# A change to a kernel

A Trainium2 kernel in Tile. Each change is traced through the code before it is run; then its result is given, and at the end why.

## The kernel

This version passes the check below.

~~~python
from contextlib import ExitStack
import concourse.bass as bass
import concourse.tile as tile
from concourse import mybir
from concourse.bass import ts
from concourse.masks import make_identity
from concourse._compat import with_exitstack
F32 = mybir.dt.float32
F32R = mybir.dt.float32r
BF16 = mybir.dt.bfloat16
I32 = mybir.dt.int32
AF = mybir.ActivationFunctionType
ALU = mybir.AluOpType
AX = mybir.AxisListType
PSUM = bass.MemoryType.PSUM
P = 128
EPS = 1e-5
NEG = -1e30
HD = 8
HB = 32
SHIFT = 96
EB = 256
@with_exitstack
def attn_moe_kernel(
    ctx: ExitStack,
    tc: tile.TileContext,
    x: bass.AP,
    wq: bass.AP,
    wk: bass.AP,
    wv: bass.AP,
    wo: bass.AP,
    b_out: bass.AP,
    wr: bass.AP,
    shared: bass.AP,
    routed: bass.AP,
    rope: bass.AP,
    out: bass.AP,
):
    nc = tc.nc
    B, T, D = x.shape
    KC = D // P
    TT = T // P
    NT = B * TT
    NH = D // HD
    NSEL = routed.shape[0] // P
    WR = routed.shape[1]
    I = WR // 3 // KC
    IC = I // P
    WS = shared.shape[1]
    IS = WS // 3 // KC
    ISC = IS // P
    G = 4
    NKV = NH // G
    NK = NKV * HD
    NC = NKV // G
    J = 3
    NS = -(-NKV // J)
    KR = SHIFT + 2 * J
    QSCALE = HD**-0.5
    FT = 4
    NTOK = NT * P
    ET = EB // P
    RW = 4
    NBLK = (2 * NTOK - NSEL) // EB + NSEL
    const = ctx.enter_context(tc.tile_pool(name="const", bufs=1))
    keep = ctx.enter_context(tc.tile_pool(name="keep", bufs=1))
    dram = ctx.enter_context(
        tc.tile_pool(name="dram", bufs=1, space=bass.MemoryType.DRAM)
    )
    small = ctx.enter_context(tc.tile_pool(name="small", bufs=4))
    shared_pool = ctx.enter_context(tc.tile_pool(name="shared", bufs=1))
    ps_mm = ctx.enter_context(tc.tile_pool(name="ps_mm", bufs=5, space=PSUM))
    ps_tp = ctx.enter_context(tc.tile_pool(name="ps_tp", bufs=2, space=PSUM))
    ps_av = ctx.enter_context(tc.tile_pool(name="ps_av", bufs=1, space=PSUM))
    early = ExitStack()
    aconst = early.enter_context(tc.tile_pool(name="aconst", bufs=1))
    work = early.enter_context(tc.tile_pool(name="work", bufs=2))
    xs = keep.tile([P, NT, D], F32, name="xs")
    records = keep.tile([P, NT, 2, RW], I32, name="records")
    rows = dram.tile([NTOK, D], F32, name="rows")
    slots = dram.tile([NSEL * NTOK, RW], I32, name="slots")
    results = dram.tile([2 * NTOK + P, D], F32, name="results")
    shared_out = dram.tile([NTOK, D], F32, name="shared_out")
    ident = const.tile([P, P], F32, name="ident")
    make_identity(nc, ident)
    def load_x(b):
        nc.sync.dma_start(
            out=xs[:, ts(b, TT), :], in_=x[b].rearrange("(t p) d -> p t d", p=P)
        )
    load_x(0)
    wqkv = aconst.tile([P, KC, D + 2 * NK], F32, name="wqkv")
    for w, lo, n in ((wq, 0, D), (wk, D, NK), (wv, D + NK, NK)):
        nc.scalar.dma_start(
            out=wqkv[:, :, lo : lo + n], in_=w.rearrange("(k p) n -> p k n", p=P)
        )
    ropes = aconst.tile([P, 2, TT, HD], F32, name="ropes")
    nc.scalar.dma_start(out=ropes, in_=rope)
    for b in range(1, B):
        load_x(b)
    wo_sb = aconst.tile([P, KC, D], F32, name="wo_sb")
    nc.scalar.dma_start(out=wo_sb, in_=wo.rearrange("(k p) n -> p k n", p=P))
    bias = aconst.tile([P, D], F32, name="bias")
    nc.scalar.dma_start(out=bias, in_=b_out.partition_broadcast(P))
    wr_sb = const.tile([P, KC, NSEL], F32, name="wr_sb")
    nc.scalar.dma_start(out=wr_sb, in_=wr)
    mask = aconst.tile([P, P], BF16, name="mask")
    nc.gpsimd.memset(mask, 0.0)
    nc.gpsimd.affine_select(
        out=mask,
        in_=mask,
        pattern=[[-1, P]],
        compare_op=ALU.is_ge,
        fill=NEG,
        base=0,
        channel_multiplier=1,
    )
    ident_b = aconst.tile([P, P], BF16, name="ident_b")
    nc.vector.tensor_copy(ident_b, ident)
    ident_r = aconst.tile([P, P], F32R, name="ident_r")
    nc.vector.tensor_copy(ident_r, ident)
    order = const.tile([P, NSEL], F32, name="order")
    for e in range(NSEL):
        nc.gpsimd.memset(order[:, e : e + 1], float(NSEL - e))
    ones = const.tile([P, P], BF16, name="ones")
    before = const.tile([P, P], BF16, name="before")
    nc.gpsimd.memset(ones, 1.0)
    nc.gpsimd.affine_select(
        out=before,
        in_=ones,
        pattern=[[1, P]],
        compare_op=ALU.is_gt,
        fill=0.0,
        base=0,
        channel_multiplier=-1,
    )
    upto = const.tile([P, NSEL, NSEL], F32, name="upto")
    nc.gpsimd.memset(upto, 1.0)
    nc.gpsimd.affine_select(
        out=upto,
        in_=upto,
        pattern=[[1, NSEL], [-1, NSEL]],
        compare_op=ALU.is_ge,
        fill=0.0,
        base=0,
        channel_multiplier=0,
    )
    def counter(name, n, step, by_partition=0):
        i = const.tile([P, n], I32, name=f"{name}_i")
        nc.gpsimd.iota(i, pattern=[[step, n]], base=0, channel_multiplier=by_partition)
        f = const.tile([P, n], F32, name=name)
        nc.vector.tensor_copy(f, i)
        return f
    region0 = counter("region0", NSEL, NTOK)
    fills = counter("fills", NTOK // EB, EB)
    blocks = counter("blocks", NBLK, 1)
    cum = const.tile([P, NT + 1, NSEL], BF16, name="cum")
    nc.vector.memset(cum[:, 0, :], 0.0)
    place1 = aconst.tile([P, J, 1], F32, name="place1")
    nc.gpsimd.memset(place1[SHIFT:P], 1.0)
    for sign, base in ((1, 0), (-1, 1)):
        nc.gpsimd.affine_select(
            out=place1[SHIFT:P],
            in_=place1[SHIFT:P],
            pattern=[[-2 * sign, J], [0, 1]],
            compare_op=ALU.is_ge,
            fill=0.0,
            base=base,
            channel_multiplier=sign,
        )
    qAs, ksts, v_aug = [], [], []
    for i in range(3):
        t = aconst.tile([P, NS * G, T], F32R, name=f"qA_{i}")
        nc.vector.memset(t[:, (NS - 1) * G :, :].bitcast(F32), 0.0)
        qAs.append(t)
        t = aconst.tile([P, NKV, T], F32R, name=f"kst_{i}")
        nc.vector.memset(t[0:SHIFT].bitcast(F32), 0.0)
        for k0 in range(0, NKV, J):
            n = min(J, NKV - k0)
            nc.scalar.copy(
                t[SHIFT:P, k0 : k0 + n, :], place1[SHIFT:P, 0:n, :].to_broadcast([P - SHIFT, n, T])
            )
        ksts.append(t)
    for i in range(3 * TT):
        t = aconst.tile([P, NKV, 32], F32, name=f"v_aug{i}")
        nc.gpsimd.memset(t, 0.0)
        nc.gpsimd.memset(t[:, :, HD : HD + 1], 1.0)
        v_aug.append(t)
    half = const.tile([P, FT], F32, name="half")
    nc.gpsimd.memset(half, -0.5)
    ws_sb = const.tile([P, WS], F32, name="ws_sb")
    per = NSEL * NTOK // P
    unused = aconst.tile([P, per, RW], I32, name="unused")
    nc.gpsimd.memset(unused, 0)
    nc.gpsimd.iota(
        unused[:, :, 1], pattern=[[0, per]], base=2 * NTOK, channel_multiplier=1
    )
    nc.gpsimd.memset(records, 0)
    nc.gpsimd.iota(
        records[:, :, :, 0], pattern=[[P, NT], [0, 2]], base=0, channel_multiplier=1
    )
    nc.gpsimd.iota(
        records[:, :, :, 1], pattern=[[2, NT], [1, 2]], base=0, channel_multiplier=2 * NT
    )
    def moments(mv, i, src):
        st = small.tile([P, 6], F32, tag="st", name="st")
        nc.vector.bn_stats(st, src)
        nc.vector.bn_aggr(mv[:, i, :], st)
    def rstd(mv, n):
        r = small.tile([P, n], F32, tag=f"rstd{n}", name="r")
        nc.gpsimd.tensor_scalar(r, mv[:, :, 1], EPS, None, ALU.add)
        nc.gpsimd.tensor_tensor(r, r, half[:, 0:n], ALU.pow)
        return r
    def normed(dst, src, mv, r, i):
        nc.vector.tensor_scalar(
            dst, src, mv[:, i, 0:1], r[:, i : i + 1], ALU.subtract, ALU.mult
        )
    timeline = []
    def at(when, step, *args):
        timeline.append((when, len(timeline), step, args))
    held = {}
    def clear_slots():
        nc.scalar.dma_start(out=slots.rearrange("(p r) c -> p r c", p=P), in_=unused)
    def load_shared():
        nc.scalar.dma_start(out=ws_sb, in_=shared)
    def norm1(b):
        mv = small.tile([P, TT, 2], F32, tag="mv1", name=f"mv1_{b}", bufs=2)
        for tt in range(TT):
            moments(mv, tt, xs[:, b * TT + tt, :])
        r = rstd(mv, TT)
        for tt in range(TT):
            xn = work.tile([P, D], F32, tag="xn", name=f"xn{b}_{tt}")
            normed(xn, xs[:, b * TT + tt, :], mv, r, tt)
            held["xn", b, tt] = xn
    def transposed(b, tt):
        xn = held.pop(("xn", b, tt))
        pt = ps_tp.tile([P, KC, P], F32, tag="tp", name=f"pxn{b}_{tt}")
        for k in range(KC):
            nc.tensor.transpose(pt[:, k, :], xn[:, ts(k, P)], ident)
        xnT = work.tile([P, KC, P], F32, tag="xnT", name=f"xnT{b}_{tt}", bufs=1)
        nc.scalar.copy(xnT, pt)
        held["xnT", b, tt] = xnT
    NHK = (D + NK) // HD
    H2 = HD // 2
    def project(b, tt):
        xnT = held.pop(("xnT", b, tt))
        pq = ps_tp.tile([P, D + 2 * NK], F32, tag="tp", name=f"pq{b}_{tt}")
        for k in range(KC):
            nc.tensor.matmul(
                pq,
                lhsT=xnT[:, k, :],
                rhs=wqkv[:, k, :],
                start=(k == 0),
                stop=(k == KC - 1),
            )
        nc.scalar.copy(
            v_aug[b % 3 * TT + tt][:, :, 0:HD],
            pq[:, D + NK :].rearrange("p (h d) -> p h d", d=HD),
        )
        heads = pq[:, 0 : D + NK].rearrange("p (h d) -> p h d", d=HD)
        ra = work.tile([P, NHK, HD], F32, tag="ra", name=f"ra{b}_{tt}", bufs=1)
        rb = work.tile([P, NHK, HD], F32, tag="rb", name=f"rb{b}_{tt}", bufs=1)
        cos, sin = ropes[:, 0, tt, :], ropes[:, 1, tt, :]
        nc.vector.tensor_tensor(
            ra, heads, cos.unsqueeze(1).to_broadcast([P, NHK, HD]), ALU.mult
        )
        for to, of in ((0, H2), (H2, 0)):
            nc.vector.tensor_tensor(
                rb[:, :, to : to + H2],
                heads[:, :, of : of + H2],
                sin[:, to : to + H2].unsqueeze(1).to_broadcast([P, NHK, H2]),
                ALU.mult,
            )
        full = work.tile([P, NHK, HD], F32, tag="full", name=f"full{b}_{tt}")
        nc.gpsimd.tensor_tensor(full, ra, rb, ALU.add)
        qs = work.tile([P, NS * G, J * HB], F32R, tag="qs", name=f"qs{b}_{tt}", bufs=1)
        ks = work.tile([P, NKV * HB], F32R, tag="ks", name=f"ks{b}_{tt}")
        held["qs", b, tt] = full, qs, ks
    def split(b, tt, i):
        full, qs, ks = held["qs", b, tt]
        if i == 0:
            to = ks.rearrange("p (h b a d) -> p h b a d", b=2, a=2, d=HD)
            of = full[:, NH:, :].unsqueeze(2).to_broadcast([P, NKV, 2, HD])
            pairs = [(to[:, :, :, 0, :], to[:, :, :, 1, :], of)]
        else:
            c, b2 = divmod(i - 1, 2)
            n = heads_in(c)
            to = qs[:, ts(c, G), 0 : n * HB].rearrange(
                "p g (j a b d) -> p j g a b d", a=2, b=2, d=HD
            )
            of = full[:, c * J * G : (c * J + n) * G, :].rearrange(
                "p (j g) d -> p j g d", g=G
            )
            pairs = [(to[:, :, :, 0, b2, :], to[:, :, :, 1, b2, :], of)]
        for low, high, of in pairs:
            nc.gpsimd.tensor_copy(high, of)
            nc.gpsimd.tensor_tensor(low, of, high, ALU.subtract)
    def heads_in(c):
        return min(J, NKV - c * J)
    def keysT(b, tt):
        ks = held["qs", b, tt][2]
        if tt == 0:
            held["kA", b] = work.tile(
                [SHIFT, NS, T], F32R, tag="kA", name=f"kA{b}", bufs=1
            )
        kA = held["kA", b]
        pt = ps_tp.tile([P, NS, P], F32, tag="tp", name=f"pkT{b}_{tt}")
        for c in range(NS):
            n = heads_in(c) * HB
            nc.tensor.matmul(
                pt[0:n, c, :],
                lhsT=ks[:, c * SHIFT : c * SHIFT + n],
                rhs=ident_r,
                start=True,
                stop=True,
            )
        whole = NKV // J
        nc.vector.tensor_copy(kA[:, 0:whole, ts(tt, P)], pt[0:SHIFT, 0:whole, :])
        if whole < NS:
            nc.vector.tensor_copy(kA[0:n, whole, ts(tt, P)], pt[0:n, whole, :])
    def keys_apart(b):
        kA, kst = held.pop(("kA", b)), ksts[b % 3]
        for j in range(J):
            n = len(range(j, NKV, J))
            part = slice(HB * j, HB * j + HB)
            nc.sync.dma_start(
                out=kst[part, j:NKV:J, :].bitcast(F32), in_=kA[part, 0:n, :].bitcast(F32)
            )
    def queriesT(b, tt, c):
        qs = held["qs", b, tt][1]
        n = heads_in(c) * HB
        pt = ps_tp.tile([P, G, P], F32, tag="tp", name=f"pqT{b}_{tt}_{c}")
        for g in range(G):
            nc.tensor.matmul(
                pt[0:n, g, :],
                lhsT=qs[:, c * G + g, 0:n],
                rhs=ident_r,
                start=True,
                stop=True,
            )
        nc.scalar.copy(qAs[b % 3][0:n, ts(c, G), ts(tt, P)], pt[0:n])
    def maxima_of(b, tt):
        width = (tt + 1) * P
        for c in range(NS):
            per = min(512 // width, heads_in(c))
            for k0 in range(0, heads_in(c), per):
                nk = min(per, heads_in(c) - k0)
                ng = 512 // (nk * width)
                for g0 in range(0, G, ng):
                    yield c, c * J + k0, nk, g0, ng
    def maxima(b, tt, c, k0, nk, g0, ng):
        qA, kst = qAs[b % 3], ksts[b % 3]
        if ("nmx", b, tt) not in held:
            held["nmx", b, tt] = small.tile(
                [P, NKV, G], F32, tag="nmx", name=f"nmx{b}_{tt}", bufs=2
            )
        nmx = held["nmx", b, tt]
        width = (tt + 1) * P
        sc = ps_mm.tile([P, ng, nk, width], F32, tag="mm", name="sc")
        for g in range(ng):
            nc.tensor.matmul(
                sc[:, g, :, :],
                lhsT=qA[0:SHIFT, c * G + g0 + g, ts(tt, P)],
                rhs=kst[0:SHIFT, k0 : k0 + nk, 0:width],
                start=True,
                stop=False,
            )
            nc.tensor.matmul(
                sc[:, g, :, width - P :],
                lhsT=ident_b,
                rhs=mask.unsqueeze(1).to_broadcast([P, nk, P]),
                start=False,
                stop=True,
            )
        nc.vector.tensor_reduce(
            nmx[:, k0 : k0 + nk, g0 : g0 + ng].rearrange("p k g -> p g k"),
            sc,
            AX.X,
            ALU.max,
            negate=True,
        )
    def split_shift(b, tt):
        nmx = held.pop(("nmx", b, tt))
        nhl = small.tile([P, NKV, 2, G], F32R, tag="nhl", name=f"nhl{b}_{tt}", bufs=2)
        nc.vector.tensor_copy(nhl[:, :, 1, :], nmx)
        nc.vector.tensor_tensor(nhl[:, :, 0, :], nmx, nhl[:, :, 1, :], ALU.subtract)
        held["nhl", b, tt] = nhl
    def shiftT(b, tt):
        nhl = held.pop(("nhl", b, tt))
        pm = ps_tp.tile([2 * NH, P], F32, tag="tp", name=f"pm{b}_{tt}")
        nc.tensor.matmul(
            pm,
            lhsT=nhl.rearrange("p k a g -> p (k a g)"),
            rhs=ident_r,
            start=True,
            stop=True,
        )
        nm = work.tile([2 * NH, P], F32R, tag="nm", name=f"nm{b}_{tt}")
        nc.vector.tensor_copy(nm, pm)
        for c in range(NS):
            n = 2 * heads_in(c)
            lo = c * J * 2 * G
            nc.sync.dma_start(
                out=qAs[b % 3][SHIFT : SHIFT + n, ts(c, G), ts(tt, P)].bitcast(F32),
                in_=nm[lo : lo + n * G, :].bitcast(F32),
            )
    def weights_of(b, kv, s, t):
        sc = ps_mm.tile([P, G, P], F32, tag="mm", name="scT")
        nc.tensor.matmul(
            sc,
            lhsT=ksts[b % 3][0:KR, kv, ts(s, P)],
            rhs=qAs[b % 3][0:KR, ts(kv // J, G), ts(t, P)],
            start=True,
            stop=True,
        )
        e = work.tile([P, G, P], F32, tag="ex", name="ex", bufs=EX)
        nc.scalar.activation(e, sc, AF.Exp, scale=QSCALE)
        if s == t:
            nc.gpsimd.affine_select(
                out=e,
                in_=e,
                pattern=[[0, G], [1, P]],
                compare_op=ALU.is_ge,
                fill=0.0,
                base=0,
                channel_multiplier=-1,
            )
        held["ex", b, kv, s, t] = e
    def values(b, c, s, t):
        if s == 0:
            held["av", b, c, t] = ps_av.tile([P, 512], F32, tag="av", name=f"av{b}_{c}_{t}")
        av = held["av", b, c, t]
        for j in range(G):
            e = held.pop(("ex", b, c * G + j, s, t))
            nc.tensor.matmul(
                av[32 * j : 32 * j + 32, :],
                lhsT=v_aug[b % 3 * TT + s][:, c * G + j, :],
                rhs=e.rearrange("p g t -> p (g t)"),
                start=(s == 0),
                stop=(s == t),
            )
        if s == t:
            avs = work.tile([P, 512], F32, tag="avs", name="avs")
            nc.vector.tensor_copy(avs, held.pop(("av", b, c, t)))
            held["avs", b, c, t] = avs
    def softmaxed(b, c, t):
        avs = held.pop(("avs", b, c, t))
        if c == 0:
            held["cx", b, t] = work.tile([P, D], F32, tag="cx", name=f"cx{b}_{t}", bufs=4)
        cx = held["cx", b, t]
        pt = ps_tp.tile([P, G, G, 32], F32, tag="tp", name="pav")
        for g in range(G):
            nc.tensor.transpose(
                pt[:, g, :, :].rearrange("p j r -> p (j r)"), avs[:, ts(g, P)], ident
            )
        rs = small.tile([P, G, G], F32, tag="rs", name="rs")
        nc.vector.reciprocal(
            rs, pt[:, :, :, HD : HD + 1].rearrange("p g j x -> p g (j x)")
        )
        nc.vector.tensor_tensor(
            cx[:, ts(c, P)].rearrange("p (j g d) -> p g j d", j=G, g=G),
            pt[:, :, :, 0:HD],
            rs.unsqueeze(3).to_broadcast([P, G, G, HD]),
            ALU.mult,
        )
    def contextT(b, t):
        cx = held.pop(("cx", b, t))
        pt = ps_tp.tile([P, KC, P], F32, tag="tp", name=f"pcx{b}_{t}")
        for k in range(KC):
            nc.tensor.transpose(pt[:, k, :], cx[:, ts(k, P)], ident)
        cxT = work.tile([P, KC, P], F32, tag="cxT", name=f"cxT{b}_{t}")
        nc.scalar.copy(cxT, pt)
        held["cxT", b, t] = cxT
    def projected(b, t):
        cxT = held.pop(("cxT", b, t))
        py = ps_tp.tile([P, D], F32, tag="tp", name=f"py{b}_{t}")
        for k in range(KC):
            nc.tensor.matmul(
                py,
                lhsT=cxT[:, k, :],
                rhs=wo_sb[:, k, :],
                start=(k == 0),
                stop=(k == KC - 1),
            )
        if t == 0:
            held["y", b] = (
                work.tile([P, TT, D], F32, tag="y", name=f"y{b}", bufs=1),
                small.tile([P, TT, 2], F32, tag="mvy", name=f"mvy{b}", bufs=2),
            )
        y, mvy = held["y", b]
        nc.vector.tensor_tensor(y[:, t, :], py, bias, ALU.add)
        moments(mvy, t, y[:, t, :])
    def norm_y(g):
        y, mvy = held["y", g]
        r = rstd(mvy, TT)
        for i in range(TT):
            normed(y[:, i, :], y[:, i, :], mvy, r, i)
    def residual(g, i):
        y, n = held["y", g][0], g * TT + i
        nc.gpsimd.tensor_tensor(xs[:, n, :], xs[:, n, :], y[:, i, :], ALU.add)
    def norm2(g):
        del held["y", g]
        mv2 = small.tile([P, TT, 2], F32, tag="mv2", name=f"mv2_{g}", bufs=2)
        for i in range(TT):
            moments(mv2, i, xs[:, g * TT + i, :])
        r = rstd(mv2, TT)
        xn = shared_pool.tile([P, TT, D], F32, tag="x2n", name=f"x2n{g}")
        for i in range(TT):
            normed(xn[:, i, :], xs[:, g * TT + i, :], mv2, r, i)
        held["x2n", g] = xn
        nc.sync.dma_start(
            out=rows[g * T : (g + 1) * T, :].rearrange("(t p) d -> p t d", p=P), in_=xn
        )
    def tokensT(g, i):
        if i == 0:
            held["x2T", g] = shared_pool.tile(
                [P, KC, T], F32, tag="x2T", name=f"x2T{g}", bufs=3
            )
        pt = ps_tp.tile([P, KC, P], F32, tag="tp", name=f"px2{g}_{i}")
        for k in range(KC):
            nc.tensor.transpose(pt[:, k, :], held["x2n", g][:, i, ts(k, P)], ident)
        nc.scalar.copy(held["x2T", g][:, :, ts(i, P)], pt)
    def sel(name, n=NSEL):
        return small.tile([P, TT, n] if n else [P, TT], F32, tag=name, name=name, bufs=2)
    def wide(a):
        return a.unsqueeze(2).to_broadcast([P, TT, NSEL])
    def logits(g):
        pl = ps_tp.tile([P, TT, NSEL], F32, tag="tp", name=f"pl{g}")
        for i in range(TT):
            for k in range(KC):
                nc.tensor.matmul(
                    pl[:, i, :],
                    lhsT=held["x2T", g][:, k, ts(i, P)],
                    rhs=wr_sb[:, k, :],
                    start=(k == 0),
                    stop=(k == KC - 1),
                )
        s = sel("s")
        nc.scalar.activation(s, pl, AF.Exp, scale=-1.0)
        held["s", g] = s
    def best(s, k):
        m, eq, pr, hot = sel(f"m{k}", 0), sel("eq"), sel("pr", 0), sel(f"hot{k}")
        nc.vector.tensor_reduce(m, s, AX.X, ALU.max)
        nc.vector.tensor_tensor(eq, s, wide(m), ALU.is_equal)
        nc.vector.tensor_tensor(
            eq, eq, order.unsqueeze(1).to_broadcast([P, TT, NSEL]), ALU.mult
        )
        nc.vector.tensor_reduce(pr, eq, AX.X, ALU.max)
        nc.vector.tensor_tensor(hot, eq, wide(pr), ALU.is_equal)
        return m, hot
    def choose(g):
        s = held.pop(("s", g))
        nc.vector.tensor_scalar_add(s, s, 1.0)
        nc.vector.reciprocal(s, s)
        m1, hot1 = best(s, 1)
        nc.vector.scalar_tensor_tensor(s, hot1, -2.0, s, ALU.mult, ALU.add)
        m2, hot2 = best(s, 2)
        chosen = small.tile([P, TT, NSEL], BF16, tag="chosen", name="chosen", bufs=2)
        nc.vector.tensor_tensor(chosen, hot1, hot2, ALU.add)
        for i in range(TT):
            n = g * TT + i
            nc.vector.tensor_tensor(
                cum[:, n + 1, :], cum[:, n, :], chosen[:, i, :], ALU.add
            )
        held["hot", g] = hot1, hot2, chosen
        den = sel("den", 0)
        nc.vector.tensor_tensor(den, m1, m2, ALU.add)
        nc.vector.reciprocal(den, den)
        for k, m in enumerate((m1, m2)):
            weight = sel(f"weight{k}", 0)
            nc.vector.tensor_tensor(weight, m, den, ALU.mult)
            held["weight", g, k] = weight
    def places(g):
        hot1, hot2, chosen = held.pop(("hot", g))
        place = ps_tp.tile([P, TT, NSEL], F32, tag="tp", name=f"place{g}")
        for i in range(TT):
            n = g * TT + i
            nc.tensor.matmul(
                place[:, i, :], lhsT=before, rhs=chosen[:, i, :], start=True, stop=False
            )
            nc.tensor.matmul(
                place[:, i, :], lhsT=ones, rhs=cum[:, n, :], start=False, stop=True
            )
        row = sel("row")
        nc.vector.tensor_tensor(
            row, place, region0.unsqueeze(1).to_broadcast([P, TT, NSEL]), ALU.add
        )
        for k, hot in enumerate((hot1, hot2)):
            to_row = sel("to_row")
            nc.vector.tensor_tensor(to_row, hot, row, ALU.mult)
            to = small.tile([P, TT], I32, tag=f"to{k}", name=f"to{k}", bufs=2)
            row_of = sel("row_of", 0)
            nc.vector.tensor_reduce(row_of, to_row, AX.X, ALU.add)
            nc.vector.tensor_copy(to, row_of)
            held["to", g, k] = to
    def scatter(g, i):
        n = g * TT + i
        for k in range(2):
            record = records[:, n, k, :]
            nc.gpsimd.tensor_copy(
                record[:, 2:3].bitcast(F32), held["weight", g, k][:, i : i + 1]
            )
            put = nc.gpsimd.indirect_dma_start(
                out=slots,
                out_offset=bass.IndirectOffsetOnAxis(
                    ap=held["to", g, k][:, i : i + 1], axis=0
                ),
                in_=record,
                in_offset=None,
            )
            tc.declare_no_dep(put.ins, group="slots", reason="slots differ")
            tc.add_to_no_dep_group("slots", put.ins)
    def parts(w, ic):
        n = ic * P * KC
        gate, up = (
            w[:, lo : lo + n].rearrange("p (k i) -> p k i", k=KC) for lo in (0, n)
        )
        return gate, up, w[:, 2 * n :].rearrange("p (i d) -> p i d", d=D)
    def gate_up(w, ic, i, xT):
        gate, up, _ = parts(w, ic)
        gu = ps_mm.tile([P, 2, EB], F32, tag="mm", name="gu")
        for half, m in enumerate((gate, up)):
            for k in range(KC):
                nc.tensor.matmul(
                    gu[:, half, :],
                    lhsT=m[:, k, ts(i, P)],
                    rhs=xT[:, k, :],
                    start=(k == 0),
                    stop=(k == KC - 1),
                )
        return gu
    def down(w, ic, act, t):
        po = ps_mm.tile([P, D], F32, tag="mm", name="po")
        d = parts(w, ic)[2]
        for k in range(ic):
            nc.tensor.matmul(
                po,
                lhsT=act[:, k, ts(t, P)],
                rhs=d[:, k, :],
                start=(k == 0),
                stop=(k == ic - 1),
            )
        return po
    def shared_gate_up(b, i):
        if i == 0:
            held["act", b] = shared_pool.tile([P, ISC, T], F32, tag="sact", name=f"sact{b}")
        x2T = held["x2T", b]
        gu = gate_up(ws_sb, ISC, i, x2T)
        th = shared_pool.tile([P, T], F32, tag="th", name="th", bufs=2)
        nc.scalar.activation(th, gu[:, 0, :], AF.Tanh, scale=0.5)
        nc.vector.scalar_tensor_tensor(th, th, 1.0, gu[:, 0, :], ALU.add, ALU.mult)
        nc.vector.scalar_tensor_tensor(
            held["act", b][:, i, :], th, 0.5, gu[:, 1, :], ALU.mult, ALU.mult
        )
    def shared_down(b, t):
        po = down(ws_sb, ISC, held["act", b], t)
        if b == B - 1:
            nc.vector.tensor_copy(acc[:, b * TT + t, :], po)
            return
        ya = shared_pool.tile([P, D], F32, tag="ya", name=f"ya{b}_{t}", bufs=2)
        nc.vector.tensor_copy(ya, po)
        by_tile = shared_out.rearrange("(p n) d -> p n d", n=NT)
        nc.sync.dma_start(out=by_tile[:, b * TT + t, :], in_=ya)
    def shared_back():
        n = (B - 1) * TT
        nc.scalar.dma_start(
            out=acc[:, 0:n, :],
            in_=shared_out.rearrange("(p n) d -> p n d", n=NT)[:, 0:n, :],
        )
    def block_table():
        pc = ps_tp.tile([P, NSEL], F32, tag="tp", name="pc")
        nc.tensor.matmul(pc, lhsT=ones, rhs=cum[:, NT, :], start=True, stop=True)
        FB = NTOK // EB
        more = const.tile([P, NSEL, FB], F32, name="more")
        nc.vector.tensor_tensor(
            more,
            pc.unsqueeze(2).to_broadcast([P, NSEL, FB]),
            fills.unsqueeze(1).to_broadcast([P, NSEL, FB]),
            ALU.is_gt,
        )
        nb = const.tile([P, NSEL], F32, name="nb")
        nc.vector.tensor_reduce(nb, more, AX.X, ALU.add)
        nbs = nb.unsqueeze(1).to_broadcast([P, NSEL, NSEL])
        run = const.tile([P, NSEL, NSEL], F32, name="run")
        nc.vector.tensor_tensor(run, upto, nbs, ALU.mult)
        end = const.tile([P, NSEL], F32, name="end")
        nc.vector.tensor_reduce(end, run, AX.X, ALU.add)
        final = const.tile([P, 1], F32, name="final")
        nc.vector.tensor_scalar_add(final, end[:, NSEL - 1 : NSEL], -1.0)
        block = const.tile([P, NBLK], F32, name="block")
        nc.vector.tensor_scalar(block, blocks, final, None, ALU.min)
        shape = [P, NBLK, NSEL]
        def by_expert(a):
            return a.unsqueeze(1).to_broadcast(shape)
        def by_block(a):
            return a.unsqueeze(2).to_broadcast(shape)
        def summed(name, a):
            t = const.tile([P, NBLK], F32, name=name)
            nc.vector.tensor_reduce(t, a, AX.X, ALU.add)
            return t
        past = const.tile(shape, F32, name="past")
        nc.vector.tensor_tensor(past, by_expert(end), by_block(block), ALU.is_le)
        expert = summed("expert", past)
        which = const.tile([P, NBLK], I32, name="which")
        nc.vector.tensor_copy(which, expert)
        nc.vector.tensor_tensor(past, past, by_expert(nb), ALU.mult)
        start = summed("start", past)
        nc.vector.tensor_tensor(start, block, start, ALU.subtract)
        nc.vector.tensor_scalar_mul(start, start, float(EB))
        first = const.tile([P, NBLK], I32, name="first")
        nc.vector.scalar_tensor_tensor(
            first, expert, float(NTOK), start, ALU.mult, ALU.add
        )
        return which, first
    def gathered(dst, src, idx):
        nc.gpsimd.indirect_dma_start(
            out=dst,
            out_offset=None,
            in_=src,
            in_offset=bass.IndirectOffsetOnAxis(ap=idx, axis=0),
        )
    def number(engine, a, b, most):
        return engine.value_load(a[0:1, b : b + 1], min_val=0, max_val=most)
    def fetch_weights(b):
        held["w", b] = wpool.tile([P, 1, WR], F32, tag="w", name=f"w{b}")
        e = number(nc.sync, which, b, NSEL - 1)
        nc.sync.dma_start(
            out=held["w", b],
            in_=routed.rearrange("(e p) w -> p e w", p=P)[:, bass.ds(e, 1), :],
        )
    def fetch_records(b):
        held["of", b] = ffn.tile([P, ET, RW], I32, tag="of", name=f"of{b}", bufs=6)
        s = number(nc.gpsimd, first, b, NSEL * NTOK - EB)
        nc.gpsimd.dma_start(
            out=held["of", b],
            in_=slots[bass.ds(s, EB), :].rearrange("(p t) c -> p t c", t=ET),
        )
    def fetch_rows(b):
        held["xg", b] = [
            ffn.tile([P, D], F32, tag="xg", name=f"xg{b}_{t}", bufs=4 * ET)
            for t in range(ET)
        ]
        for t in range(ET):
            gathered(held["xg", b][t], rows, held["of", b][:, t, 0:1])
    def block_gate_up(w, xg, b):
        pt = ps_tp.tile([P, KC, EB], F32, tag="tp", name=f"pxg{b}")
        for t in range(ET):
            for k in range(KC):
                nc.tensor.transpose(pt[:, k, ts(t, P)], xg[t][:, ts(k, P)], ident)
        xgT = ffn.tile([P, KC, EB], F32, tag="xgT", name=f"xgT{b}")
        nc.scalar.copy(xgT, pt)
        act = ffn.tile([P, IC, EB], F32, tag="act", name=f"act{b}")
        for i in range(IC):
            gu = gate_up(w, IC, i, xgT)
            sg = ffn.tile([P, EB], F32, tag="sg", name="sg", bufs=3)
            nc.scalar.activation(sg, gu[:, 0, :], AF.Silu)
            nc.vector.tensor_tensor(act[:, i, :], sg, gu[:, 1, :], ALU.mult)
        return act
    def block_down(w, b, act):
        of = held.pop(("of", b))
        for t in range(ET):
            po = down(w, IC, act, t)
            y = ffn.tile([P, D], F32, tag="yb", name=f"yb{b}_{t}", bufs=4)
            nc.vector.tensor_scalar(y, po, of[:, t, 2:3].bitcast(F32), None, ALU.mult)
            nc.gpsimd.indirect_dma_start(
                out=results,
                out_offset=bass.IndirectOffsetOnAxis(ap=of[:, t, 1:2], axis=0),
                in_=y,
                in_offset=None,
            )
    def fetch_results(g):
        held["ye", g] = ffn.tile([P, FT, 2, D], F32, tag="ye", name=f"ye{g}", bufs=4)
        nc.sync.dma_start(
            out=held["ye", g],
            in_=results[0 : 2 * NTOK, :].rearrange("(p n k) d -> p n k d", n=NT, k=2)[
                :, ts(g, FT), :, :
            ],
        )
    def finish(g, tiles):
        some = slice(tiles[0], tiles[-1] + 1)
        y0, y1 = (held["ye", g][:, some, k, :] for k in range(2))
        lo, n = g * FT + tiles[0], len(tiles)
        a = acc[:, lo : lo + n, :]
        nc.gpsimd.tensor_tensor(y0, y0, y1, ALU.add)
        nc.vector.tensor_tensor(a, a, y0, ALU.add)
        mv3 = small.tile([P, n, 2], F32, tag="mv3", name=f"mv3_{g}", bufs=2)
        for j in range(n):
            moments(mv3, j, a[:, j, :])
        r = rstd(mv3, n)
        mr = small.tile([P, n], F32, tag="mr", name="mr", bufs=2)
        nc.vector.scalar_tensor_tensor(mr, mv3[:, :, 0], -1.0, r, ALU.mult, ALU.mult)
        for j in range(n):
            nc.scalar.activation(
                a[:, j, :], a[:, j, :], AF.Identity, scale=r[:, j : j + 1], bias=mr[:, j : j + 1]
            )
        nc.vector.tensor_tensor(a, a, xs[:, lo : lo + n, :], ALU.add)
        nc.sync.dma_start(
            out=out.rearrange("b (t p) d -> p (b t) d", p=P)[:, lo : lo + n, :], in_=a
        )
    EX = 9
    at(-0.9, clear_slots)
    at(-0.5, load_shared)
    for b in range(B):
        at(b - 1.98, norm1, b)
        for tt in range(TT):
            a = b - 1.95 + 0.45 * tt
            at(a, transposed, b, tt)
            at(a + 0.05, project, b, tt)
            for i in range(1 + 2 * NS):
                at(a + 0.09 + 0.03 * i, split, b, tt, i)
            at(a + 0.16, keysT, b, tt)
            for c in range(NS):
                at(a + 0.22 + 0.06 * c, queriesT, b, tt, c)
        at(b - 1.3, keys_apart, b)
        when = b - 0.98
        for tt in range(TT):
            for m in maxima_of(b, tt):
                at(when, maxima, b, tt, *m)
                when += 0.032
            at(when + 0.001, split_shift, b, tt)
            at(when + 0.03, shiftT, b, tt)
        unit = 0.98 / (NC * 3 * G)
        when = b
        for c in range(NC):
            for t in range(TT):
                for s in range(t + 1):
                    for j in range(G):
                        at(when, weights_of, b, c * G + j, s, t)
                        when += unit
                    at(when + 0.05, values, b, c, s, t)
                at(when + 0.1, softmaxed, b, c, t)
                if c == NC - 1:
                    at(when + 0.15, contextT, b, t)
                    at(when + 0.19, projected, b, t)
        last = b == B - 1
        a = b + (1.175 if last else 1.22)
        at(a, norm_y, b)
        for t in range(TT):
            at(a + 0.02 + 0.01 * t, residual, b, t)
        at(a + 0.07, norm2, b)
        for t in range(TT):
            at(a + 0.12 + 0.02 * t, tokensT, b, t)
        at(a + 0.16, logits, b)
        at(a + 0.2, choose, b)
        at(a + 0.26, places, b)
        for t in range(TT):
            at(a + 0.28 + 0.03 * t, scatter, b, t)
    spans = {b: (b + 1.45, b + 2.45) for b in range(B - 4)}
    spans[B - 4] = B - 2.55, B - 1.4
    spans[B - 3] = B - 1.4, B - 0.1
    spans[B - 2] = B, B + 0.8
    for b, (a, z) in spans.items():
        step = (z - a) / (ISC + 2 * TT)
        for i in range(ISC):
            at(a + step * i, shared_gate_up, b, i)
        for t in range(TT):
            at(a + step * (ISC + 2 * t), shared_down, b, t)
    def free_early():
        nonlocal acc, wpool, ffn
        early.close()
        late = ctx.enter_context(tc.tile_pool(name="late", bufs=1))
        acc = late.tile([P, NT, D], F32, name="acc")
        wpool = ctx.enter_context(tc.tile_pool(name="wpool", bufs=3))
        ffn = ctx.enter_context(tc.tile_pool(name="ffn", bufs=2))
    def make_table():
        nonlocal which, first
        which, first = block_table()
    acc = wpool = ffn = which = first = None
    AHEAD = 2
    at(B + 0.26, free_early)
    at(B + 0.44, make_table)
    at(B + 0.5, fetch_weights, 0)
    at(B + 0.51, fetch_weights, 1)
    for b in range(AHEAD + 1):
        at(B + 0.56 + 0.01 * b, fetch_records, b)
    for b in range(AHEAD):
        at(B + 0.6 + 0.01 * b, fetch_rows, b)
    with tc.manual_schedule():
        for _, _, step, args in sorted(timeline, key=lambda e: e[:2]):
            step(*args)
    pending = None
    for b in range(NBLK):
        if b + AHEAD + 1 < NBLK:
            fetch_records(b + AHEAD + 1)
        if b + AHEAD < NBLK:
            fetch_weights(b + AHEAD)
            fetch_rows(b + AHEAD)
        w = held.pop(("w", b))[:, 0, :]
        act = block_gate_up(w, held["xg", b], b)
        if pending is not None:
            block_down(*pending)
        pending = (w, b, act)
        if b == NBLK // 2:
            shared_back()
    block_down(*pending)
    for i in range(ISC):
        shared_gate_up(B - 1, i)
    for t in range(TT):
        shared_down(B - 1, t)
    NF = NT // FT
    for g in range(NF - 1):
        fetch_results(g)
        finish(g, range(FT))
    fetch_results(NF - 1)
    finish(NF - 1, range(FT - TT))
    finish(NF - 1, range(FT - TT, FT))
def _rope_constants(np, T, dim, theta=10000.0):
    f = np.float32
    inv = (f(1.0) / np.power(f(theta), np.arange(0, dim, 2, dtype=f) / f(dim))).astype(f)
    freqs = np.outer(np.arange(T, dtype=f), inv).astype(f)
    cos, sin = np.cos(freqs), np.sin(freqs)
    both = np.stack([np.concatenate([cos, cos], 1), np.concatenate([-sin, sin], 1)])
    return np.ascontiguousarray(
        both.reshape(2, T // 128, 128, dim).transpose(2, 0, 1, 3).astype(f)
    )
def kernel(**inputs):
    import numpy as np
    import concourse.bacc as bacc
    from concourse.bass_utils import run_bass_kernel_spmd as run
    def given(name):
        return np.asarray(inputs["L0_" + name])
    def rows_inner(w):
        u, o, i = w.shape
        return np.ascontiguousarray(w.reshape(u, o, i // 128, 128).transpose(0, 3, 2, 1))
    x = given("attn_x")
    D = x.shape[2]
    arrays = {"x": x}
    for name in ("Wq", "Wk", "Wv", "Wo", "b_out"):
        arrays[name] = given("attn_" + name)
    arrays["w_router"] = rows_inner(given("ffn_w_router")[None])[0]
    def laid_out(w):
        return rows_inner(w).transpose(1, 0, 2, 3).reshape(128, w.shape[0], -1)
    sg, su, sd = (given("ffn_" + name) for name in ("sg", "su", "sd"))
    one = [w.reshape(1, -1, D) for w in (sg, su)] + [sd.transpose(1, 0, 2).reshape(1, D, -1)]
    arrays["shared"] = np.concatenate([laid_out(w)[:, 0] for w in one], 1)
    three = [laid_out(given("ffn_" + name)) for name in ("wg", "wu", "wd")]
    arrays["routed"] = np.concatenate(three, 2).transpose(1, 0, 2).reshape(-1, three[0].shape[2] * 3)
    arrays["rope"] = _rope_constants(np, x.shape[1], HD)
    nc = bacc.Bacc("TRN2", target_bir_lowering=False, num_devices=1)
    fed, args = {}, []
    for name, a in arrays.items():
        a = np.ascontiguousarray(a)
        fed[f"in_{name}"] = a
        args.append(
            nc.dram_tensor(
                f"in_{name}", a.shape, mybir.dt.from_np(a.dtype), kind="ExternalInput"
            ).ap()
        )
    args.append(nc.dram_tensor("out_0", x.shape, F32, kind="ExternalOutput").ap())
    with tile.TileContext(nc) as tc:
        attn_moe_kernel(tc, *args)
    return run(nc, [fed], core_ids=[0]).results[0]["out_0"]
~~~

## The check

Each version is built for the chip and then run in the instruction-level simulator with its race detector on. The run must end, and the outputs must be finite and agree with the reference within bounds. A version can fail by a data race, a semaphore race, a deadlock, NaN or inf, wrong values, a read of memory that it has not written, or a refusal by the build. The simulator fills memory that was never written with NaN and refuses most reads of bytes that still belong to an earlier tile. Tile gives a tile its slot at its first write; tiles of one tag take their slots in the order in which the code first writes them, while other ready work may be reordered; a deadlock over slots is found when the kernel is built.

## Change 1, to the kernel above

~~~diff
--- before.py
+++ after.py
@@ -62,6 +62,7 @@
     ET = EB // P
     RW = 4
     NBLK = (2 * NTOK - NSEL) // EB + NSEL
+    NMOST = NBLK - NSEL // 2
     const = ctx.enter_context(tc.tile_pool(name="const", bufs=1))
     keep = ctx.enter_context(tc.tile_pool(name="keep", bufs=1))
     dram = ctx.enter_context(
@@ -710,7 +711,9 @@
         nc.vector.scalar_tensor_tensor(
             first, expert, float(NTOK), start, ALU.mult, ALU.add
         )
-        return which, first
+        used = const.tile([P, 1], I32, name="used")
+        nc.vector.tensor_copy(used, end[:, NSEL - 1 : NSEL])
+        return which, first, used
     def gathered(dst, src, idx):
         nc.gpsimd.indirect_dma_start(
             out=dst,
@@ -862,9 +865,9 @@
         wpool = ctx.enter_context(tc.tile_pool(name="wpool", bufs=3))
         ffn = ctx.enter_context(tc.tile_pool(name="ffn", bufs=2))
     def make_table():
-        nonlocal which, first
-        which, first = block_table()
-    acc = wpool = ffn = which = first = None
+        nonlocal which, first, used
+        which, first, used = block_table()
+    acc = wpool = ffn = which = first = used = None
     AHEAD = 2
     at(B + 0.26, free_early)
     at(B + 0.44, make_table)
@@ -877,19 +880,32 @@
     with tc.manual_schedule():
         for _, _, step, args in sorted(timeline, key=lambda e: e[:2]):
             step(*args)
+    def rest_of_blocks(b, used):
+        if b == NBLK:
+            return
+        with tc.If(used > b):
+            fetch_records(b)
+            fetch_weights(b)
+            fetch_rows(b)
+            w = held.pop(("w", b))[:, 0, :]
+            block_down(w, b, block_gate_up(w, held.pop(("xg", b)), b))
+            rest_of_blocks(b + 1, used)
+    rest_of_blocks(
+        NMOST, nc.values_load(used[0:1, 0:1], min_val=0, max_val=NBLK)
+    )
     pending = None
-    for b in range(NBLK):
-        if b + AHEAD + 1 < NBLK:
+    for b in range(NMOST):
+        if b + AHEAD + 1 < NMOST:
             fetch_records(b + AHEAD + 1)
-        if b + AHEAD < NBLK:
+        if b + AHEAD < NMOST:
             fetch_weights(b + AHEAD)
             fetch_rows(b + AHEAD)
         w = held.pop(("w", b))[:, 0, :]
-        act = block_gate_up(w, held["xg", b], b)
+        act = block_gate_up(w, held.pop(("xg", b)), b)
         if pending is not None:
             block_down(*pending)
         pending = (w, b, act)
-        if b == NBLK // 2:
+        if b == NMOST // 2:
             shared_back()
     block_down(*pending)
     for i in range(ISC):
~~~

### Trace

**Step 1. Diff in order.**
- `NMOST = NBLK - NSEL // 2`: a Python constant.
- `block_table` gains a const tile `used` [P, 1] I32, copied from `end[:, NSEL-1:NSEL]`, and returns three values.
- `make_table` and the `None` line gain the name `used`.
- `rest_of_blocks` is new. It nests `tc.If(used > b)` for b = NMOST..NBLK-1. Each level touches tags `of`, `w`, `xg`, `xgT`, `act`, `sg`, `yb`, PSUM tags `tp` and `mm`, and DRAM `slots`, `rows`, `results`. It is called before the main loop with a value from `nc.values_load`.
- The main loop runs to NMOST, `xg` is popped, and `shared_back` moves to NMOST // 2.

**Step 2. Real numbers.** `gate_up` feeds `xT` of width T into a tile of width EB = 256, so T = 256, TT = 2 and ET = 2. B and NSEL come with the inputs and are not printed. For illustration take NTOK = 2048 and NSEL = 8. Then NBLK = 4088 // 256 + 8 = 15 + 8 = 23, NMOST = 19, and the nested levels are b = 19, 20, 21, 22.

**Step 3. Is every needed block computed exactly where it must be?** `nb` counts blocks per expert, `run` is the prefix product with `upto`, and `end[NSEL-1]` is the total. Its largest value is NBLK: that is the worst case over NSEL experts of ceil(count/256) when the counts sum to 2·NTOK. Main blocks 0..18 always run. With a total of 21, level 19 is taken (21 > 19), level 20 is taken (21 > 20), and level 21 is not (21 > 21 is false). Blocks 0..20 are covered. With a total of 17, no level is taken, and main blocks 17 and 18 repeat block 16 through `ALU.min` with `final`. They rewrite the same rows with the same data, and the bounds of nesting match monotone conditions. No block is lost.

**Step 4. Is the number read right?** `used` is the tile written by `tensor_copy` from small exact fp32 integers to I32. `end` is equal on all partitions because `pc` comes from an all-ones `lhsT`, so partition 0 suffices. The range 0..NBLK contains it. The copy is VectorE, SBUF to SBUF, legal for that engine. Its write happens at B + 0.44 inside the manual schedule, ahead of `values_load`, and Tile tracks that read after write. The body of `values_load` is not printed. `tc.If` takes such a runtime comparison.

**Step 5. Python names.** `used` is assigned `None` in the kernel's scope before `make_table` is called, so `nonlocal` binds. The parameter `used` of `rest_of_blocks` shadows it and is passed on in recursion. The argument expression is evaluated after the timeline has run, so it is a tile and not `None`. `fetch_records(b)` for b = 22 reads `first[0:1, 22:23]`. `first` has NBLK columns, so this is in bounds.

**Step 6. Slots at entry to the first If.** The timeline has fetched `w0`, `w1`, records 0..2 and rows 0, 1.
- `w`: 3 slots, 2 held, 1 free.
- `of`: 6 slots, 3 held, 3 free.
- `xg`: 8 slots, 4 held, 4 free.

Level 19 takes one `w`, one `of` and two `xg`. Could level 20 wait for `w0`, which only the later main loop frees? Slots come from a free pool rather than a fixed rotation, so level 20 needs only that `w19` be released. The last accessor of `w19` is the last `down` of level 19, written before `rest_of_blocks(b + 1, used)`.

**Step 7. Does the Python variable `w` keep the slot through the recursion?** It stays alive in the outer frame. A release depends on the tile's accessors, though, and the passing code supports this: it never popped `held["xg", b]`, yet ran 2·NBLK `xg` tiles through 8 slots. A living Python reference therefore does not hold a slot. It also makes the new `pop` of `xg` harmless, since each key is read once. At levels 20, 21 and 22 the one free `w` slot is reused in turn, serial but not circular.

**Step 8. Other tags inside the If.** `xgT` and `act` have 2 slots and none held, since no main block has started. `sg` has 3 and `yb` 4. `mm` has 5 banks and `tp` 2, whose earlier users, the last timeline steps, end without anything from the loop. `tp` wants KC·EB fp32 for `pxg`. D + 2·NK must fit one bank as `pq`, and KC = 2 gives 512 fp32, the same bank as in the old loop.

**Step 9. Order of first writes after the If.** The main loop at b = 0 fetches records 3, weights 2 and rows 2. `w2` takes the slot freed by the conditional tiles, `of3` likewise. Main b = 1 needs a slot for `w3`: `w0` is freed after `block_down` of block 0, which is emitted at b = 1. `fetch_weights(3)` comes earlier in code, but the DMA merely waits while PE continues. `block_down(0)` needs nothing from `w3`. This is the old pattern. Last trips: b = 16 fetches weights 18 and rows 18, and records 18 went at b = 15. At b = 17 and 18 nothing is fetched, and `w17`, `w18` exist. If NSEL differs, NMOST still exceeds AHEAD because the first term is large.

**Step 10. DRAM order.** The conditional `fetch_records` reads `slots` after the scatters. The no-dependency group names only the scatters among themselves, so the read still waits for them. `rows` is complete after `norm2(B-1)`. The scatters in the If write `results`, which `fetch_results` reads at the end. Tile's tracking carries accesses made in the If to later instructions. Repeated blocks write the same `results` rows as an earlier scatter, possibly one from the If (none when used ≤ NMOST, since the If is not taken then; when it is taken, main blocks are all distinct). Padding rows from 2·NTOK up are shared but never read. Scatter against scatter on `results` is tracked as before.

**Step 11. Uninitialised reads.** Rows 0..2·NTOK-1 of `results` are all written when all `used` blocks run, shown in step 3. Tiles allocated in an untaken branch are read only in that branch. `pending` starts after the If. `acc` is filled by `shared_back` at b = 9 and by `shared_down(B-1)`, both before `finish`. `shared_out` was written by spans ending at B + 0.8, inside the timeline.

**Step 12. Rules and space.** The added const tile is 4 bytes per partition before padding. The new bodies use the same instructions as the loop. Value loads for `which` and `first` sit inside the If on their own engines. Conditional increments on semaphores are Tile's to balance, as it generates every semaphore here. The nesting depth NSEL // 2 costs branches, not data registers per level beyond those loads.

**Step 13. Weighing.** No certain fault was found. The riskiest new access is the third `w` slot reused at each nested level while `w0` and `w1` stay held. The written order, with the last `down` of one level before the recursive call, closes it together with release by accessors. The residual risk lies in unseen If handling of slots and semaphores. The forecast is that the version passes; a slot deadlock would be the next guess.

Verdict before the run: it passes the check (chance of passing: 74 in 100).

### Result

The version deadlocked.

~~~text
DeadlockException: Deadlock detected!
Tile of19_5811 (needed by I-5810, BassTileConditionalBlock from kernel.py::886) is waiting for a slot of tag 'of' of pool 'ffn' (bufs=6); only 3 of that tag's slots are held (by of0_5718, of1_5729, of2_5754), but this control-flow block can't start until as many are free as its body uses.
If the tiles on a line above must be live at the same time, raise bufs= for their tag or give some of them another tag.
  line 965, in kernel: with tile.TileContext(nc) as tc:
~~~

## Trying a fix

The message is about the outermost block, I-5810, whose first 'of' tile is of19. Tag 'of' has bufs=6 and of0, of1 and of2 hold three, so three are free, and the block needs as many free as its whole body uses. The line that sets this off is `rest_of_blocks(b + 1, used)` inside the If: it puts all NSEL // 2 levels into one body, one 'of' each. Four levels, likely with NSEL = 8, already exceed three. Step 6 counted one level at a time. The same slip touches 'w', with one slot free of three, and 'xg', with four free of eight against two per level. A repair must bound each body's demand. Separate blocks need one 'of', one 'w' and two 'xg' each, whatever NSEL is; raising bufs would pay for whole weight tiles.

~~~diff
--- before.py
+++ after.py
@@ -881,8 +881,7 @@
         for _, _, step, args in sorted(timeline, key=lambda e: e[:2]):
             step(*args)
-    def rest_of_blocks(b, used):
-        if b == NBLK:
-            return
-        with tc.If(used > b):
+    total = nc.values_load(used[0:1, 0:1], min_val=0, max_val=NBLK)
+    for b in range(NMOST, NBLK):
+        with tc.If(total > b):
             fetch_records(b)
             fetch_weights(b)
@@ -890,8 +889,4 @@
             w = held.pop(("w", b))[:, 0, :]
             block_down(w, b, block_gate_up(w, held.pop(("xg", b)), b))
-            rest_of_blocks(b + 1, used)
-    rest_of_blocks(
-        NMOST, nc.values_load(used[0:1, 0:1], min_val=0, max_val=NBLK)
-    )
     pending = None
     for b in range(NMOST):
~~~

Each block now asks for one 'of' of three free, one 'w' of one free and two 'xg' of four free, and gives them back before the next block. Every test compares the same total, so the same blocks run as under nesting. The tight count is 'w', with nothing to spare. New costs are one test per extra block and a total kept in registers across them. Handling of DMAs inside a conditional block remains unseen, but a pass is likely. Chance of passing: 77 in 100.

The patched version passed the check.

The pass confirms that separate blocks can start beside the prefetched tiles; it does not show how a nested body's demand is counted against bufs. The patch cures the fault, and the one hunk pair also covers `w` and `xg`. It gives up the skipping of deeper tests after a false one. "A repair must bound each body's demand" is too strong: freeing the held slots first could also do, if a body's demand on a tag is capped at its bufs. The patched version was not run on a chip.

## Why change 1 failed

The deciding rule is in the message, with the demand capped at the tag's bufs: a control-flow block whose tiles of a tag are all first written inside it starts only when that tag has as many free slots as its whole body uses. Tile schedules a conditional block as one unit, so its tiles cannot wait one by one for slots that code placed after the block frees. Before the change the loop was plain Python: each fetch waited alone for its slot, while the `block_down` calls that free the older tiles went ahead.

On a chip. The build stops while the instructions are being ordered, so no program exists and nothing reaches a chip.

The trace in hindsight. Steps 6 and 7 went wrong. Step 6 counted the held slots correctly ("`of`: 6 slots, 3 held, 3 free") but charged only level 19 against them: "Level 19 takes one `w`, one `of` and two `xg`". Step 7 then let deeper levels reuse a slot, "serial but not circular". Both treated slots inside an `If` as needed only tile by tile, as in straight code.

The whole body, with the trace's own NSEL = 8, holds 4 `of` tiles against 3 free slots. For `w` it holds 4 (3 if the demand is capped at the tag's bufs) against 1 free, and for `xg` 8 against 4 free. Step 6's count for one level is right for the patched version, where each block holds one level.

Step 13 named a slot deadlock as the next guess, but held that the written order and release by accessors close the risk. They do not free the slots held at the block's entry, whose holders have their last uses in code placed after it.

To carry over. When a Tile conditional is placed between prefetches and the loop that consumes them, compare, for each tag they share and of which the body uses no tile written before it, the slots free at entry with all the tiles of the whole body, nested blocks included, the demand capped at the tag's bufs. The message's rule is that the block cannot start until as many are free as its body uses.
